# A change to a kernel

A Trainium2 kernel in raw Bass. Each change is traced through the code before it is run; then its result is given, and at the end why.

## The inputs

From the reference program:

~~~python
kernel_name = 'mk_decoder_preln_d2_seqx_r4_c4dda0'
~~~

The reference program's inputs, by name, type and shape:

~~~text
x: float32 [16, 100, 256]
ctx_1024: float32 [16, 361, 256]
mask_BxS2_ik1: int32 [16, 361]
L0_attn_ln1_g: float32 [256]
L0_attn_ln1_b: float32 [256]
L0_attn_Wq: float32 [256, 1024]
L0_attn_bq: float32 [1024]
L0_attn_Wk: float32 [256, 1024]
L0_attn_bk: float32 [1024]
L0_attn_Wv: float32 [256, 1024]
L0_attn_bv: float32 [1024]
L0_attn_Wg: float32 [256, 1024]
L0_attn_bg: float32 [1024]
L0_attn_decay_logit: float32 [16]
L0_attn_Wo: float32 [1024, 256]
L0_attn_bo: float32 [256]
L0_attn_ln2_g: float32 [256]
L0_attn_ln2_b: float32 [256]
L0_attn_W1: float32 [256, 1024]
L0_attn_b1: float32 [1024]
L0_attn_W2: float32 [1024, 256]
L0_attn_b2: float32 [256]
L0_xattn_Wq: float32 [256, 16, 64]
L0_xattn_bq: float32 [16, 64]
L0_xattn_Wk: float32 [256, 16, 64]
L0_xattn_bk: float32 [16, 64]
L0_xattn_Wv: float32 [256, 16, 64]
L0_xattn_bv: float32 [16, 64]
L0_xattn_Wo: float32 [16, 64, 256]
L0_xattn_bo: float32 [256]
L0_ffn_weight: float32 [256, 256]
L0_ffn_bias: float32 [256]
L0_ffn_delta_w: float32 [256, 8]
L0_ffn_delta_act: float32 [1]
L1_attn_W_attn: float32 [768, 256]
L1_attn_b_attn: float32 [768]
L1_attn_W_proj: float32 [256, 256]
L1_attn_b_proj: float32 [256]
L1_attn_rel_emb: float32 [32, 16]
L1_xattn_Wq: float32 [256, 256]
L1_xattn_Wk: float32 [256, 256]
L1_xattn_Wv: float32 [256, 256]
L1_ffn_w_gate: float32 [768, 256]
L1_ffn_w_up: float32 [768, 256]
L1_ffn_w_down: float32 [256, 768]
~~~

## The kernel

This version passes the check below. Parts that the changes do not touch are left out, as marked.

~~~python
from contextlib import ExitStack, contextmanager
import numpy as np
import concourse.bass as bass
from concourse import mybir
ALU = mybir.AluOpType
ACT = mybir.ActivationFunctionType
F32 = mybir.dt.float32
I32 = mybir.dt.int32
F32R = mybir.dt.float32r
AX_X = mybir.AxisListType.X
AXES_XY = mybir.AxisListType.XY
ds = bass.ds
B, T, D = 16, 100, 256
S = 361
P = 128
KD = D // P
H, DH = 16, 64
C = H * DH
KC = C // P
DH1 = D // H
G = 4
NG = B // G
N = G * T
I1 = 768
KI = I1 // P
BLOCK = 32
KS = [(k * P, min(P, S - k * P)) for k in range((S + P - 1) // P)]
NS = len(KS)
SP = S + S % 2
PI = 16
EPS = 1e-5
ROUND = 12582912.0
EXPONENT = 0x7F800000
BUCKETS, MAX_DISTANCE = 32, 128
LINE = 2 * T - 1
MASKED = -1e30
MASK_FILL = -99999.0
VECTORS = [("L0_attn_ln1_g", 2), ("L0_attn_ln1_b", 2), ("L0_attn_bq", 8), ("L0_attn_bk", 8), ("L0_attn_bv", 8),
# ... lines 39 to 44 left out
NV = _n
def vec_col(vec, name, c):
    return vec[:, COL[name] + c:COL[name] + c + 1]
class Chain:
    def __init__(self, engine, sem):
        self.engine, self.sem, self.base, self.n = engine, sem, 0, 0
    def link(self, instruction):
        instruction.then_inc(self.sem, 1)
        self.n += 1
        self.engine.wait_ge(self.sem, self.base + self.n)
    @contextmanager
    def rounds(self, i, count, per, first=0):
        before = self.base + self.n
        self.base, self.n = i * per + (before - first * per), 0
        yield
        assert self.n == per, f"a round links {self.n} ops, not {per}"
        self.base, self.n = before + count * per, 0
def decoder_kernel(nc, a, out):
    with ExitStack() as ctx:
        def sem(name):
            return ctx.enter_context(nc.semaphore(name))
        def sb(name, shape, dt=F32, scope=ctx):
            return scope.enter_context(nc.sbuf_tensor(name, shape, dt))
        bank = [ctx.enter_context(nc.psum_tensor(f"bank{k}", [P, 512], F32)) for k in range(8)]
        ident = sb("ident", [P, P])
# ... lines 70 to 82 left out
        wv1 = sb("wv1", [P, KD, D])
        wproj = sb("wproj", [P, KD, D])
        bq1 = sb("bq1", [P, 4])
        bk1 = sb("bk1", [P, 4])
# ... lines 87 to 174 left out
            relb = sb("relb", [T, 4, 4, T], scope=s)
            bproj = sb("bproj", [T, D], scope=s)
            bv1 = sb("bv1", [T, D], scope=s)
            mirror = sb("mirror", [T, T], scope=s)
            zTb = sb("zTb", [P, KD, 2 * T], scope=s)
            q1T = sb("q1T", [P, 4, 2 * T], scope=s)
            k1T = sb("k1T", [P, 4, 2 * T], scope=s)
            v1 = sb("v1", [T, 2, H, DH1 + 1], scope=s)
            s1 = sb("s1", [T, 2, H, T], scope=s)
            p1T = sb("p1T", [T, 2, H, T], scope=s)
            mx1 = sb("mx1", [T, 2, H], scope=s)
            rs1 = sb("rs1", [T, 2, H], scope=s)
            y1 = sb("y1", [T, 2, D], scope=s)
            y1T = sb("y1T", [P, 2, KD, T], scope=s)
# ... lines 189 to 207 left out
        scratch = nc.dram_tensor("line_scratch", [H, LINE], F32, kind="Internal").ap()
# ... lines 209 to 224 left out
        xa_s, xa_max, xa_exp, xa_p = sem("xa_s"), sem("xa_max"), sem("xa_exp"), sem("xa_p")
        xa_t, xa_pT, xa_av, xa_o, xa_wo, xa_x = sem("xa_t"), sem("xa_pT"), sem("xa_av"), sem("xa_o"), sem("xa_wo"), sem("xa_x")
        ff_q, ff_t, ff_c, ff_mm, ff_x = sem("ff_q"), sem("ff_t"), sem("ff_c"), sem("ff_mm"), sem("ff_x")
        a1_zb, a1_qkv, a1_sb, a1_s, a1_sub = sem("a1_zb"), sem("a1_qkv"), sem("a1_sb"), sem("a1_s"), sem("a1_sub")
        a1_exp, a1_t, a1_ca, a1_cd, a1_av = sem("a1_exp"), sem("a1_t"), sem("a1_ca"), sem("a1_cd"), sem("a1_av")
        a1_v = sem("a1_v")
        a1_y, a1_yt, a1_yc, a1_pr, a1_x, a1_ones = sem("a1_y"), sem("a1_yt"), sem("a1_yc"), sem("a1_pr"), sem("a1_x"), sem("a1_ones")
        xc_in = [sem(f"xc_in{r}") for r in range(G)]
        x1_mask = sem("x1_mask")
# ... lines 234 to 243 left out
        VEC_DMAS = len(VECTORS) + 1
        BIAS_DMAS = 4 + 8
        RAW_DMAS = 9 + 2
        prep_all = {"transposes": 0}
        def quads():
            jobs = []
            for k in range(KD):
                jobs.append([(raw_attn[:, m, k * P:(k + 1) * P], None) for m in range(4)] + [("qk", k, 0)])
            jobs.append([(raw_attn[:, 4 + m, k * P:(k + 1) * P], None) for k in range(KD) for m in range(2)] + [("v", wv1, 0)])
            jobs.append([(raw_proj[:, m, k * P:(k + 1) * P], None) for k in range(KD) for m in range(2)] + [("v", wproj, 0)])
            jobs.append([(raw_v[:, m, k * P:(k + 1) * P], None) for k in range(KD) for m in range(2)] + [("v", wvx, 0)])
            for need, raw, dst in ((1, raw_up, wup), (2, raw_gate, wgate)):
                for k in range(KD):
                    jobs.append([(raw[:, m, k * P:(k + 1) * P], None) for m in range(4)] + [("cols", dst[:, k, 0:4 * P], need)])
                jobs.append([(raw[:, 4 + m, k * P:(k + 1) * P], None) for k in range(KD) for m in range(2)] + [("tail", dst, need)])
            for i in range(3):
                jobs.append([(raw_down[:, m, (2 * i + j) * P:(2 * i + j + 1) * P], None) for j in range(2) for m in range(2)]
                            + [("down", i, 3)])
            jobs.append([(raw_ffn[:, m, k * P:(k + 1) * P], None) for k in range(KD) for m in range(2)] + [("ffn", wffn, 4)])
            return jobs
        JOBS = quads()
        SB = [[5, 6, 7, 0], [1, 2, 3, 4]]
        TURN = {1: 3 * NG + 1, 2: 4 * NG + 2, 3: 4 * NG + 3, 4: 4 * NG + 4}
        HEAD = range(H)
        TAIL = {0: H - 3, 1: H - 2, 3: H - 1}
        def item_bank(n):
            return bank[(n + 1) % 3 if n < 8 else n - 5 if n < 10 else (n - 10) % 3]
        def copied(n, odd):
            return n + 1 if n < 10 else 10 + (n - 10) // 2 + (1 if (n - 10) % 2 >= odd else 0)
        COPIED = 13
        def pair(c, e):
            return slice(e * DH, (e + 1) * DH), 2 * c + e
        @block.sync
        def _(sp):
            sp.dma_start(x[:], a["x"].rearrange("b t d -> t b d")).then_inc(x_in, 16)
            sp.dma_start(ident[:], a["identity"]).then_inc(consts_in, 16)
            sp.dma_start(onehot[:], a["bucket_onehot"]).then_inc(consts_in, 16)
            sp.dma_start(rel[0:BUCKETS, :], a["L1_attn_rel_emb"]).then_inc(consts_in, 16)
# ... lines 282 to 299 left out
            for k, dst in enumerate((bq1, bk1)):
                for j in range(4):
                    src = battn[k * D:(k + 1) * D].rearrange("(c j d) -> j d c", j=4, d=DH1)[j]
                    sp.dma_start(dst[32 * j:32 * j + DH1, :], src, allow_slow_non_contiguous=True).then_inc(bias_in, 16)
            sp.wait_ge(prep_line, 1)
            sp.dma_start(scratch, line[:]).then_inc(line_in, 16)
# ... lines 306 to 310 left out
            def load_ctx(b):
                src = a["ctx_1024"][b]
                for k, (k0, n) in enumerate(KS):
                    sp.dma_start(cx[0:n, k, :], src[..., k0:k0 + n, :] if len(src.shape) == 2 else src[:, k0:k0 + n, :]
                                 .rearrange("a s d -> s (a d)")).then_inc(cx_in, 16)
# ... lines 316 to 320 left out
            sp.wait_ge(ff_x, NG + 1)
            sp.dma_start(bproj[:], a["L1_attn_b_proj"].partition_broadcast(T)).then_inc(relb_in, 16)
            sp.dma_start(bv1[:], battn[2 * D:3 * D].partition_broadcast(T)).then_inc(relb_in, 16)
            sp.dma_start(mirror[:], a["mirror"]).then_inc(relb_in, 16)
            for j in range(4):
                src = bass.AP(tensor=scratch.tensor, offset=j * LINE, ap=[[1, T], [4 * LINE, 4], [1, T]])
                sp.dma_start(relb[:, j], src).then_inc(relb_in, 16)
            def load_1(b, r):
                src, m = a["ctx_1024"][b], a["mask_BxS2_ik1"][b]
                if len(src.shape) == 3:
                    src, m = src.rearrange("a s d -> (a s) d"), m.rearrange("a s -> (a s)")
                for k, (k0, n) in enumerate(KS):
                    sp.dma_start(xc[0:n, r, k, :], src[k0:k0 + n, :]).then_inc(xc_in[r], 16)
                sp.dma_start(mask_i[:, r, :], m.partition_broadcast(T)).then_inc(xc_in[r], 16)
# ... lines 335 to 374 left out
        def _(pe):
# ... lines 376 to 383 left out
            def transposes(banks, count):
                for k in range(KD):
                    for t in range(G):
                        mm = pe.transpose(bank[banks + k][:, t * T:(t + 1) * T], u[:, t, k * P:(k + 1) * P],
                                          ident[0:T, 0:T])
                    mm.then_inc(count, 1)
            def norm_transposes(n):
                with pe.Fori(0, NG) as g:
                    pe.wait_ge(ln_z[n], g + 1)
                    transposes(0, ln_t[n])
                    pe.wait_ge(ln_done[n], KD * g + KD)
            def all_transposes(n):
                for g in range(NG):
                    pe.wait_ge(ln_z[n], g + 1)
                    if g >= 2:
                        pe.wait_ge(ln_done[n], KD * (g - 1))
                    for k in range(KD):
                        for t in range(G):
                            mm = pe.transpose(bank[KD * (g % 2) + k][:, t * T:(t + 1) * T],
                                              z[:, G * g + t, k * P:(k + 1) * P], ident[0:T, 0:T])
                        mm.then_inc(ln_t[n], 1)
                pe.wait_ge(ln_done[n], KD * NG)
# ... lines 406 to 459 left out
            def split_matmul(o, wh, wl, mh, ml, start, stop):
                pe.matmul(o, wh, mh, start=start, stop=False)
                pe.matmul(o, wh, ml, start=False, stop=False)
                return pe.matmul(o, wl, mh, start=False, stop=stop)
            def context(k, o):
                for kt, (k0, r) in enumerate(KS):
                    mm = pe.transpose(o[:, k0:k0 + r], cx[0:r, kt, k * P:(k + 1) * P], ident[0:r, 0:r])
                mm.then_inc(xa_ct, 1)
            def transposed(b, j, first=False):
                pe.wait_ge(xa_p, H * b + j + 1)
                if j >= 2 or not first:
                    pe.wait_ge(xa_pT, H * b + j - 1)
                for kt, (k0, r) in enumerate(KS):
                    mm = pe.transpose(bank[3 + j % 2][0:r, kt * T:(kt + 1) * T], prob[:, j % 4, k0:k0 + r], ident[0:T, 0:T])
                mm.then_inc(xa_t, 1)
            def weighted(b, m, first=False):
                pe.wait_ge(xa_pT, H * b + 2 * m + 2)
                if m >= 2 or not first:
                    pe.wait_ge(xa_o, KC * b + m - 1)
                for kt, (k0, r) in enumerate(KS):
                    mm = pe.matmul(bank[5 + m % 2][:, 0:2 * T], vv[0:r, kt, m * P:(m + 1) * P], pT[0:r, m % 2, kt, :],
                                   start=(kt == 0), stop=(kt == NS - 1))
                mm.then_inc(xa_av, 1)
            def output_product(b, o=bank[7]):
                if b is not None:
                    pe.wait_ge(xa_oT, KC * b + KC)
                for m in range(KC):
                    mm = split_matmul(o[0:T, 0:D], oTh[:, m, :], oTl[:, m, :], wxoh[:, m, :], wxol[:, m, :], m == 0, m == KC - 1)
                mm.then_inc(xa_wo, 1)
            def batch(b, first, last):
                pe.wait_ge(xa_cl, KD * b + KD)
                for n in range(PI):
# ... lines 492 to 527 left out
                for h in HEAD:
# ... lines 529 to 536 left out
                    split_matmul(bank[h % 3][0:T, 0:SP], qzh[:, h, :], qzl[:, h, :], kTh[:, h // 2, :], kTl[:, h // 2, :],
                                 True, True).then_inc(xa_s, 1)
                    if h >= 3:
                        transposed(b, h - 3, first)
# ... lines 541 to 581 left out
            pe.wait_ge(relb_in, 112)
            pe.wait_ge(bias_in, 16 * BIAS_DMAS)
            pe.wait_ge(a1_ones, 1)
            with pe.Fori(0, B // 2) as i:
                for n, w in enumerate((wq1, wk1)):
                    for m in range(4):
                        for k in range(KD):
                            mm = pe.matmul(bank[2 * n + m // 2][:, (m % 2) * 2 * T:(m % 2 + 1) * 2 * T],
                                           w[:, k, m * P:(m + 1) * P], zT[:, k, ds(2 * T * i, 2 * T)],
                                           start=(k == 0), stop=(k == KD - 1))
                        if m % 2:
                            mm.then_inc(a1_qkv, 1)
                pe.wait_ge(a1_zb, i + 1)
                for p in range(2):
                    for k in range(KD):
                        mm = pe.matmul(bank[4][0:T, p * D:(p + 1) * D], zTb[:, k, p * T:(p + 1) * T], wv1[:, k, :],
                                       start=(k == 0), stop=(k == KD - 1))
                mm.then_inc(a1_qkv, 1)
                pe.wait_ge(a1_sb, 4 * i + 4)
                for p in range(2):
                    for j in range(4):
                        if p == 1 and j == 3:
                            pe.wait_ge(a1_v, i + 1)
                        for c in range(4):
                            dst = bank[SB[p][j]][0:T, c * T:(c + 1) * T]
                            pe.matmul(dst, mirror[:], relb[:, j, c, :], start=True, stop=False)
                            mm = pe.matmul(dst, q1T[32 * j:32 * j + 32, c, p * T:(p + 1) * T],
                                           k1T[32 * j:32 * j + 32, c, p * T:(p + 1) * T], start=False, stop=True)
                        mm.then_inc(a1_s, 1)
                for p in range(2):
                    for j in range(4):
                        pe.wait_ge(a1_exp, 8 * i + 4 * p + j + 1)
                        for c in range(4):
                            mm = pe.transpose(bank[SB[p][j]][0:T, c * T:(c + 1) * T], s1[:, p, 4 * j + c, :], ident[0:T, 0:T])
                        mm.then_inc(a1_t, 1)
                for p in range(2):
                    pe.wait_ge(a1_ca, 4 * i + 2 * p + 2)
                    pe.wait_ge(a1_cd, 4 * i + 2 * p + 2)
                    pe.wait_ge(a1_v, i + 1)
                    for j in range(4):
                        for c in range(4):
                            h = 4 * c + j
                            mm = pe.matmul(bank[5 + p][0:T, h * 17:(h + 1) * 17], p1T[:, p, 4 * j + c, :], v1[:, p, h, :],
                                           start=True, stop=True)
                    mm.then_inc(a1_av, 1)
                for p in range(2):
                    pe.wait_ge(a1_y, 2 * i + p + 1)
                    for k in range(KD):
                        mm = pe.transpose(bank[(7, 0)[p]][:, k * T:(k + 1) * T], y1[:, p, k * P:(k + 1) * P], ident[0:T, 0:T])
                    mm.then_inc(a1_yt, 1)
                for p in range(2):
                    pe.wait_ge(a1_yc, 2 * i + p + 1)
                    for k in range(KD):
                        mm = pe.matmul(bank[1 + p][0:T, 0:D], y1T[:, p, k, :], wproj[:, k, :], start=(k == 0), stop=(k == KD - 1))
                    mm.then_inc(a1_pr, 1)
                pe.wait_ge(a1_x, i + 1)
            all_transposes(3)
            with pe.Fori(0, NG) as g:
                for m in range(KD):
# ... lines 641 to 688 left out
            def spread(n):
                rows_n = T if n == 0 else P
                pe.wait_ge(f1_am, n + 1)
                pe.transpose(bank[7][0:1, 0:rows_n], amax[0:rows_n, 60:61], ident[0:rows_n, 0:rows_n]).then_inc(f1_amt, 1)
                pe.wait_ge(f1_sc, n + 1)
                pe.matmul(bank[7][:, 256:257], ones[0:1, :], sc[0:1, 30:31], start=True, stop=True).then_inc(f1_scb, 1)
            spread(0)
            norm_transposes(4)
# ... lines 697 to 717 left out
        def _(act):
            def deviation(turn):
                act.wait_ge(var_ready, turn)
                nc.scalar.activation(std, moments[:, :, 1], ACT.Sqrt, bias=eps[0:T, :]).then_inc(std_ready, 1)
            def column(name, c):
                return vec[:, COL[name] + c:COL[name] + c + 1]
            def norm_copies(n, first_turn, per):
                with act.Fori(0, NG) as g:
                    for r in range(per):
                        deviation(first_turn + per * g + r + 1)
                    for k in range(KD):
                        act.wait_ge(ln_t[n], KD * g + k + 1)
                        dst = zT[:, k, ds(N * g, N)]
                        if n == 0:
                            nc.scalar.activation(dst, bank[k][:, 0:N], ACT.Identity, scale=column("L0_attn_ln1_g", k),
                                                 bias=column("L0_attn_ln1_b", k)).then_inc(ln_done[n], 1)
                        else:
                            nc.scalar.copy(dst, bank[k][:, 0:N]).then_inc(ln_done[n], 1)
# ... lines 736 to 744 left out
            def all_copies(n, turn):
                act.wait_ge(var_ready, turn)
                nc.scalar.activation(std_all[:], moments_all[:, :, 1], ACT.Sqrt, bias=eps[0:T, :]).then_inc(std_ready, 1)
                for g in range(NG):
                    for k in range(KD):
                        act.wait_ge(ln_t[n], KD * g + k + 1)
                        nc.scalar.copy(zT[:, k, N * g:N * (g + 1)], bank[KD * (g % 2) + k][:, 0:N]).then_inc(ln_done[n], 1)
# ... lines 752 to 782 left out
            with act.Fori(0, NG) as g:
                for c in range(KC):
# ... lines 785 to 789 left out
                    nc.scalar.activation(gate0[:, p, :], bank[4 * p + 3][:, 0:N], ACT.Sigmoid,
                                         bias=column("L0_attn_bg", c)).then_inc(l0_g, 1)
                deviation(2 * NG + g + 1)
                for k in range(KD):
                    act.wait_ge(l0_t, KD * g + k + 1)
                    nc.scalar.activation(zT[:, k, ds(N * g, N)], bank[4 + k][:, 0:N], ACT.Identity,
                                         scale=column("L0_attn_ln2_g", k), bias=column("L0_attn_ln2_b", k)).then_inc(l0_h, 1)
                for c in range(KC):
                    act.wait_ge(l0_w1, KC * g + c + 1)
                    nc.scalar.activation(outs[:, c, :], bank[c % 4][:, 0:N], ACT.Gelu,
                                         bias=column("L0_attn_b1", c)).then_inc(l0_gelu, 1)
            all_copies(1, TURN[1])
            act.wait_ge(wx_in, 64)
# ... lines 803 to 806 left out
            act.wait_ge(xa_wl, 3)
            def probabilities(b, j, first=False):
                m = j // 2
                if j % 2 == 0 and (m >= 2 or not first):
                    act.wait_ge(xa_av, KC * b + m - 1)
                act.wait_ge(xa_t, H * b + j + 1)
                src = bank[3 + j % 2]
                half = slice((j % 2) * T, (j % 2 + 1) * T)
                nc.scalar.copy(pT[:, m % 2, 0:2, half], src[:, 0:2 * T].rearrange("p (k q) -> p k q", k=2))
                r = KS[2][1]
                nc.scalar.copy(pT[0:r, m % 2, 2, half], src[0:r, 2 * T:3 * T]).then_inc(xa_pT, 1)
            def heads_out(b, m, first=False):
                if m >= 2 or not first:
                    act.wait_ge(xa_oT, KC * b + m - 1)
                act.wait_ge(xa_av, KC * b + m + 1)
                nc.scalar.copy(pairs[:, m % 2, :], bank[5 + m % 2][:, 0:2 * T]).then_inc(xa_o, 1)
            def act_batch(b, first, last):
                if not first:
                    heads_out(b - 1, KC - 3)
                for n in range(PI):
# ... lines 827 to 829 left out
                    if n < 8:
                        nc.scalar.activation(kTh[:, n, :], o[:, 0:SP], ACT.Identity,
                                             bias=column("L0_xattn_bk", n)).then_inc(xa_act, 1)
                    elif n < 10:
                        for m in range(4):
# ... lines 835 to 880 left out
            act.wait_ge(bias_in, 16 * BIAS_DMAS)
            nc.scalar.mul(bq1[:], bq1[:], DH1 ** -0.5).then_inc(act_link, 1)
            act.wait_ge(act_link, 3)
            with act.Fori(0, B // 2) as i:
                nc.scalar.copy(zTb[:], zT[:, :, ds(2 * T * i, 2 * T)]).then_inc(a1_zb, 1)
                for p in range(2):
                    for j in range(4):
                        act.wait_ge(a1_sub, 8 * i + 4 * p + j + 1)
                        nc.scalar.activation(s1[:, p, 4 * j:4 * j + 4, :], s1[:, p, 4 * j:4 * j + 4, :],
                                             ACT.Exp).then_inc(a1_exp, 1)
                for p in range(2):
                    for j in range(2):
                        act.wait_ge(a1_t, 8 * i + 4 * p + j + 1)
                        nc.scalar.copy(p1T[:, p, 4 * j:4 * j + 4, :], bank[SB[p][j]][0:T, 0:4 * T]
                                       .rearrange("k (c q) -> k c q", c=4)).then_inc(a1_ca, 1)
                for p in range(2):
                    act.wait_ge(a1_yt, 2 * i + p + 1)
                    nc.scalar.copy(y1T[:, p], bank[(7, 0)[p]][:, 0:KD * T].rearrange("p (k q) -> p k q", k=KD))\
                        .then_inc(a1_yc, 1)
            all_copies(3, TURN[3])
            with act.Fori(0, NG) as g:
                for m in range(KD):
                    act.wait_ge(x1_q, KD * g + m + 1)
# ... lines 904 to 920 left out
            act.wait_ge(var_ready, TURN[4])
            nc.scalar.activation(std_all[:], moments_all[:, :, 1], ACT.Sqrt, bias=eps[0:T, :]).then_inc(std_ready, 1)
            with act.Fori(0, NG) as g:
                for k in range(KD):
# ... lines 925 to 931 left out
            def rounded(turn, g, col):
                part = gt[:, :, ds(N * g, N)]
                nc.scalar.activation(part, part, ACT.Identity, scale=sc[:, col:col + 1], bias=sc[:, 32:33]).then_inc(f1_r, 1)
            def sigmoid(g):
                act.wait_ge(f1_g, g + 1)
                act.wait_ge(f1_p, g + 1)
                nc.scalar.activation(tm[:, 0], gt[:, :, ds(N * g, N)], ACT.Sigmoid).then_inc(act_link, 1)
                act.wait_ge(act_link, g + 4)
                nc.scalar.activation(tm[:, 0], tm[:, 0], ACT.Identity, scale=65536.0, bias=sc[:, 32:33]).then_inc(f1_sig, 1)
            act.wait_ge(f1_ca, 2 * KI * NG)
            act.wait_ge(f1_k, 1)
# ... lines 943 to 952 left out
        def _(dve):
# ... lines 954 to 970 left out
            def all_rows(turn):
                for b in range(B):
                    ins = nc.vector.bn_stats(stats_all[:, b, :], x[:, b, :])
                link(ins)
                for b in range(B):
                    ins = nc.vector.bn_aggr(moments_all[:, b, :], stats_all[:, b, :])
                ins.then_inc(var_ready, 1)
                dve.wait_ge(std_ready, turn)
                link(nc.vector.reciprocal(rstd_all[:], std_all[:]))
            def all_normalized(group):
                for b in range(G * group, G * group + G):
                    ins = nc.vector.tensor_scalar(z[:, b, :], x[:, b, :], moments_all[:, b, 0:1], rstd_all[:, b:b + 1],
                                                  ALU.subtract, ALU.mult)
                return ins
            def row_of(tensor, g, t):
                return tensor[:, ds(G * g + t, 1), :].rearrange("p a d -> p (a d)")
            def norm(n):
                all_rows(TURN[n])
                for g in range(NG):
                    all_normalized(g).then_inc(ln_z[n], 1)
            def blocks(ap):
                return ap.rearrange("p (n e) -> p n e", e=BLOCK)
            def over(ap, n):
                return ap.unsqueeze(2).broadcast_to([ap.shape[0], n, BLOCK])
            def fp4(src, n, scale, inv, va, vb, by):
                link(nc.vector.tensor_reduce(scale, blocks(src), AX_X, ALU.max, apply_absolute_value=True))
                link(nc.vector.tensor_scalar(scale, scale, 1e-30, None, ALU.max))
                link(nc.vector.tensor_scalar(inv.bitcast(I32), scale.bitcast(I32), EXPONENT, None, ALU.bitwise_and))
                link(by())
                link(nc.vector.reciprocal(inv, scale))
                link(nc.vector.tensor_tensor(blocks(va), blocks(src), over(inv, n), ALU.mult))
                link(nc.vector.tensor_scalar(va, va, 6.0, -6.0, ALU.min, ALU.max))
                link(nc.vector.tensor_scalar(vb.bitcast(I32), va.bitcast(I32), EXPONENT, None, ALU.bitwise_and))
                link(nc.vector.tensor_scalar(vb, vb, 1.0, ROUND / 2, ALU.max, ALU.mult))
                link(nc.vector.tensor_tensor(va, va, vb, ALU.add))
                link(nc.vector.tensor_tensor(va, va, vb, ALU.subtract))
# ... lines 1007 to 1067 left out
            def rest(dst, src, high, bias=None):
                if bias is None:
                    return nc.vector.tensor_tensor(dst, src, high.bitcast(F32), ALU.subtract)
                return nc.vector.scalar_tensor_tensor(dst, src, bias, high.bitcast(F32), ALU.add, ALU.subtract)
            def normalized(b, j):
                dve.wait_ge(xa_exp, H * b + j + 1)
                link(nc.vector.reciprocal(rsum[:, j:j + 1], psum_[:, j:j + 1]))
                nc.vector.tensor_scalar(prob[:, j % 4, :], prob[:, j % 4, :], rsum[:, j:j + 1], None,
                                        ALU.mult).then_inc(xa_p, 1)
            def added(b):
                dve.wait_ge(xa_wo, b + 2)
                row = x[:, ds(b, 1), :].rearrange("p a d -> p (a d)")
                link(nc.vector.tensor_tensor(row, bank[7][0:T, 0:D], row, ALU.add))
                nc.vector.tensor_tensor(row, row, bo1[:], ALU.add).then_inc(xa_x, 1)
            def dve_batch(b, first, last):
                if not first:
                    normalized(b - 1, H - 2)
# ... lines 1085 to 1107 left out
                for h in HEAD:
# ... lines 1109 to 1111 left out
                    nc.vector.tensor_reduce(nmx[:, h:h + 1], bank[h % 3][0:T, 0:S], AX_X, ALU.max,
                                            negate=True).then_inc(xa_max, 1)
                    if not last and h in (3, 9):
                        k = h // 9
# ... lines 1116 to 1128 left out
            dve.wait_ge(xa_wo, 1)
            nc.vector.tensor_tensor(bo1[:], bank[5][0:T, 0:D], bo1[:], ALU.add).then_inc(xa_x, 1)
            dve.wait_ge(xa_x, 1)
            for k in range(KD):
# ... lines 1133 to 1142 left out
            def quantized(g):
                link(layer_norm(lambda t: row_of(x, g, t), lambda t: u[:, t, :], TURN[1] + g + 1))
                flat = u[:].rearrange("p t d -> p (t d)")
                n = G * D // BLOCK
                fp4(flat, n, fscale[:], finv[:], fa[:], fb[:],
                    lambda: nc.vector.tensor_scalar(fscale[:], finv[:], 0.25, act_scale[0:T, 0:1], ALU.mult, ALU.mult))
                nc.vector.tensor_tensor(blocks(flat), blocks(fa[:]), over(fscale[:], n), ALU.mult).then_inc(ff_q, 1)
            def products_added(g):
                for t in range(G):
                    dve.wait_ge(ff_mm, G * g + t + 1)
                    row = row_of(x, g, t)
                    link(nc.vector.tensor_tensor(row, bank[4 + t][0:T, 0:D], row, ALU.add))
                    ins = nc.vector.tensor_tensor(row, row, bffn[:], ALU.add)
                ins.then_inc(ff_x, 1)
# ... lines 1157 to 1165 left out
            dve.wait_ge(relb_in, 112)
            dve.wait_ge(a1_ones, 1)
            dve.wait_ge(act_link, 3)
            with dve.Fori(0, B // 2) as i, chain.rounds(i, B // 2, 8 + 2 * 3):
                for n, (dst, bias) in enumerate(((q1T, bq1), (k1T, bk1))):
                    for m in (0, 2):
                        dve.wait_ge(a1_qkv, 5 * i + 2 * n + m // 2 + 1)
                        nc.vector.tensor_tensor(dst[:, m:m + 2, :], bank[2 * n + m // 2][:, 0:4 * T]
                                                .rearrange("p (m q) -> p m q", m=2),
                                                bias[:, m:m + 2].unsqueeze(2).broadcast_to([P, 2, 2 * T]),
                                                ALU.add).then_inc(a1_sb, 1)
                dve.wait_ge(a1_qkv, 5 * i + 5)
                heads = lambda ap: ap.rearrange("p (h d) -> p h d", d=DH1)
                for p in range(2):
                    ins = nc.vector.tensor_tensor(v1[:, p, :, 0:DH1], heads(bank[4][0:T, p * D:(p + 1) * D]), heads(bv1[:]),
                                                  ALU.add)
                ins.then_inc(a1_v, 1)
                for p in range(2):
                    for j in range(4):
                        dve.wait_ge(a1_s, 8 * i + 4 * p + j + 1)
                        src = bank[SB[p][j]][0:T, 0:4 * T].rearrange("q (c k) -> q c k", c=4)
                        mx = mx1[:, p, 4 * j:4 * j + 4]
                        link(nc.vector.tensor_reduce(mx, src, AX_X, ALU.max))
                        nc.vector.tensor_tensor(s1[:, p, 4 * j:4 * j + 4, :], src, mx.unsqueeze(2).broadcast_to([T, 4, T]),
                                                ALU.subtract).then_inc(a1_sub, 1)
                for p in range(2):
                    for j in range(2, 4):
                        dve.wait_ge(a1_t, 8 * i + 4 * p + j + 1)
                        nc.vector.tensor_copy(p1T[:, p, 4 * j:4 * j + 4, :], bank[SB[p][j]][0:T, 0:4 * T]
                                              .rearrange("k (c q) -> k c q", c=4)).then_inc(a1_cd, 1)
                for p in range(2):
                    dve.wait_ge(a1_av, 2 * i + p + 1)
                    av = bank[5 + p][0:T, 0:H * (DH1 + 1)].rearrange("q (h e) -> q h e", h=H)
                    link(nc.vector.reciprocal(rs1[:, p], av[:, :, DH1]))
                    nc.vector.tensor_tensor(heads(y1[:, p]), av[:, :, 0:DH1], rs1[:, p].unsqueeze(2).broadcast_to([T, H, DH1]),
                                            ALU.mult).then_inc(a1_y, 1)
                for p in range(2):
                    dve.wait_ge(a1_pr, 2 * i + p + 1)
                    row = x[:, ds(2 * i + p, 1), :].rearrange("p a d -> p (a d)")
                    link(nc.vector.tensor_tensor(row, bank[1 + p][0:T, 0:D], row, ALU.add))
                    link(nc.vector.tensor_tensor(row, row, bproj[:], ALU.add))
                dve.sem_inc(a1_x, 1)
            norm(3)
            with dve.Fori(0, NG) as g, chain.rounds(g, NG, 4 * G):
                for r in range(G):
# ... lines 1211 to 1217 left out
                for r in range(G):
# ... lines 1219 to 1221 left out
                    link(nc.vector.tensor_tensor(sx[:, r, :], sx[:, r, :], mask_n[:, r, :], ALU.add))
                    nc.vector.tensor_reduce(nmx2[:, r:r + 1], sx[:, r, :], AX_X, ALU.max, negate=True).then_inc(x1_m, 1)
                for r in range(G):
                    dve.wait_ge(x1_e, G * g + r + 1)
# ... lines 1226 to 1228 left out
                    nc.vector.scalar_tensor_tensor(row, bank[2 + r % 2][0:T, 0:D], rsum2[:, r:r + 1], row, ALU.mult,
                                                   ALU.add).then_inc(x1_x, 1)
            dve.wait_ge(x1_x, B)
            def common_scale(n, rows_n, unit=1.0):
                part = (lambda r: unit) if isinstance(unit, float) else (lambda r: unit[0:r, :])
                dve.wait_ge(f1_amt, n + 1)
                link(nc.vector.tensor_reduce(sc[0:1, 31:32], bank[7][0:1, 0:rows_n], AX_X, ALU.max))
                link(nc.vector.tensor_scalar(sc[0:1, 31:32], sc[0:1, 31:32], part(1), 1.0 / 32767.0, ALU.mult, ALU.mult))
                nc.vector.tensor_scalar(sc[0:1, 30:31], sc[0:1, 31:32], 1e-12, None, ALU.max).then_inc(f1_sc, 1)
                dve.wait_ge(f1_scb, n + 1)
                link(nc.vector.tensor_copy(sc[:, n:n + 1], bank[7][:, 256:257]))
                link(nc.vector.reciprocal(sc[:, 8 + n:9 + n], sc[:, n:n + 1]))
                link(nc.vector.tensor_scalar(sc[:, 16 + n:17 + n], sc[:, 8 + n:9 + n], part(P), None, ALU.mult))
            def quantize(dst, src, mid, n):
                r = src.shape[0]
                link(nc.vector.tensor_scalar(mid, src, sc[0:r, 8 + n:9 + n], ROUND, ALU.mult, ALU.add))
                link(nc.vector.tensor_scalar(mid, mid, ROUND, 32767.0, ALU.subtract, ALU.min))
                return nc.vector.tensor_scalar(dst, mid, -32768.0, sc[0:r, n:n + 1], ALU.max, ALU.mult)
# ... lines 1247 to 1251 left out
            nc.vector.tensor_reduce(amax[0:T, 60:61], z[:].rearrange("p b d -> p (b d)"), AX_X, ALU.max,
                                    apply_absolute_value=True).then_inc(f1_am, 1)
            common_scale(0, T)
            with dve.Fori(0, NG) as g, chain.rounds(g, NG, 2):
                quantize(u[:], z[:, ds(G * g, G), :], u[:], 0).then_inc(ln_z[4], 1)
                dve.wait_ge(ln_t[4], KD * g + KD)
            def widest(src, col):
                return nc.vector.tensor_reduce(amax[:, ds(col, 1)], src, AXES_XY, ALU.max, apply_absolute_value=True)
            def all_widest(first):
                nc.vector.tensor_reduce(amax[:, 60:61], amax[:, first:first + NG], AX_X, ALU.max).then_inc(f1_am, 1)
            cols = lambda tensor, g: tensor[:, :, ds(N * g, N)]
            with dve.Fori(0, NG) as g, chain.rounds(g, NG, 1):
                dve.wait_ge(f1_ca, KI * g + KI)
                link(widest(cols(up, g), g))
            def unrounded(part):
                return nc.vector.tensor_scalar(part, part, ROUND, 32767.0, ALU.subtract, ALU.min)
# ... lines 1268 to 1280 left out
            def gate_quantized(g):
                dve.wait_ge(f1_r, g + 1)
                part = cols(gt, g)
                link(unrounded(part))
                nc.vector.tensor_scalar(part, part, -32768.0, sc[:, 2:3], ALU.max, ALU.mult).then_inc(f1_g, 1)
            def gated(g):
                part = cols(gt, g)
                dve.wait_ge(f1_sig, g + 1)
                link(nc.vector.tensor_scalar(tm[:, 0], tm[:, 0], ROUND, 0.0, ALU.subtract, ALU.max))
                nc.vector.scalar_tensor_tensor(part, tm[:, 0], 65535.0, part, ALU.min, ALU.mult).then_inc(f1_p, 1)
                dve.wait_ge(f1_p, g + 2)
                link(widest(part, g + 2 * NG))
# ... lines 1293 to 1322 left out
def bucket_table():
    distance = np.arange(LINE) - (T - 1)
    back = np.maximum(-distance, 0)
    exact = BUCKETS // 2
    far = exact + (np.log(np.maximum(back, 1) / exact) / np.log(MAX_DISTANCE / exact) * (BUCKETS - exact)).astype(np.int64)
    bucket = np.where(back < exact, back, np.minimum(far, BUCKETS - 1))
    table = np.zeros((BUCKETS + 1, LINE), np.float32)
    table[bucket, np.arange(LINE)] = 1.0
    table[BUCKETS] = np.where(distance > 0, MASKED, 0.0)
    return table
_INS = ["x", "ctx_1024", "mask_BxS2_ik1"] + ["L0_attn_" + n for n in (
# ... lines 1334 to 1338 left out
def kernel(**inputs):
# ... lines 1340 to 1349 left out
    for name, v in data.items():
        arrays[f"in_{name}_dram"] = v
        aps[name] = nc.dram_tensor(f"in_{name}_dram", v.shape, _mybir.dt.from_np(v.dtype), kind="ExternalInput").ap()
    out = nc.dram_tensor("out_dram", (B, T, D), F32, kind="ExternalOutput").ap()
# ... lines 1354 to 1357 left out
~~~

## The check

Each version is built for the chip and then run in the instruction-level simulator with its race detector on. The run must end, and the outputs must be finite and agree with the reference within bounds. A version can fail by a data race, a semaphore race, a deadlock, NaN or inf, wrong values, a read of memory that it has not written, or a refusal by the build. The simulator fills memory that was never written with NaN and refuses most reads of bytes that still belong to an earlier tile. The race detector takes semaphore waits and drains, with what follows from them, as order. Queue order serves between TensorE's matmuls and transposes, except in the row-tile case below; on another engine it does not order a compute instruction's write after an earlier compute instruction's read, whatever the distance. It also counts as data races, when nothing orders them, two engines on one PSUM bank and 32-partition quadrant, reads included; two matmuls from different row tiles of one tiling mode into one bank and quadrant; and two Pool instructions in which different Q7 cores both read or both write the same 16 partitions, the cores being counted from each operand's start partition. A wait on an engine's compute instruction covers its earlier compute instructions. Most reads of SBUF or PSUM bytes last written under another tensor's name are refused, padding included.

## Change 1, to the kernel above

~~~diff
--- before.py
+++ after.py
@@ -225,9 +225,10 @@
         xa_s, xa_max, xa_exp, xa_p = sem("xa_s"), sem("xa_max"), sem("xa_exp"), sem("xa_p")
         xa_t, xa_pT, xa_av, xa_o, xa_wo, xa_x = sem("xa_t"), sem("xa_pT"), sem("xa_av"), sem("xa_o"), sem("xa_wo"), sem("xa_x")
         ff_q, ff_t, ff_c, ff_mm, ff_x = sem("ff_q"), sem("ff_t"), sem("ff_c"), sem("ff_mm"), sem("ff_x")
-        a1_zb, a1_qkv, a1_sb, a1_s, a1_sub = sem("a1_zb"), sem("a1_qkv"), sem("a1_sb"), sem("a1_s"), sem("a1_sub")
+        a1_zb, a1_qk, a1_sb, a1_s, a1_sum, a1_max = (sem("a1_zb"), sem("a1_qk"), sem("a1_sb"), sem("a1_s"), sem("a1_sum"),
+                                                     sem("a1_max"))
         a1_exp, a1_t, a1_ca, a1_cd, a1_av = sem("a1_exp"), sem("a1_t"), sem("a1_ca"), sem("a1_cd"), sem("a1_av")
-        a1_v = sem("a1_v")
+        a1_v, a1_vm, a1_rb = sem("a1_v"), sem("a1_vm"), sem("a1_rb")
         a1_y, a1_yt, a1_yc, a1_pr, a1_x, a1_ones = sem("a1_y"), sem("a1_yt"), sem("a1_yc"), sem("a1_pr"), sem("a1_x"), sem("a1_ones")
         xc_in = [sem(f"xc_in{r}") for r in range(G)]
         x1_mask = sem("x1_mask")
@@ -262,7 +263,8 @@
             jobs.append([(raw_ffn[:, m, k * P:(k + 1) * P], None) for k in range(KD) for m in range(2)] + [("ffn", wffn, 4)])
             return jobs
         JOBS = quads()
-        SB = [[5, 6, 7, 0], [1, 2, 3, 4]]
+        PAIRS, SETS = B // 2, range(8)
+        SB, TB = [7, 4, 2, 3, 0, 1, 5, 6], [7, 4, 5, 6, 7, 4, 5, 6]
         TURN = {1: 3 * NG + 1, 2: 4 * NG + 2, 3: 4 * NG + 3, 4: 4 * NG + 4}
         HEAD = range(H)
         TAIL = {0: H - 3, 1: H - 2, 3: H - 1}
@@ -582,59 +584,83 @@
             pe.wait_ge(relb_in, 112)
             pe.wait_ge(bias_in, 16 * BIAS_DMAS)
             pe.wait_ge(a1_ones, 1)
-            with pe.Fori(0, B // 2) as i:
+            for j in range(4):
+                mm = pe.matmul(bank[j][0:T, 0:4 * T], mirror[:], relb[:, j].rearrange("q c k -> q (c k)"), start=True, stop=True)
+            mm.then_inc(a1_rb, 1)
+            pe.wait_ge(a1_sb, 1)
+            def queries_keys(i, first=False):
                 for n, w in enumerate((wq1, wk1)):
                     for m in range(4):
+                        r = 2 * n + m // 2
+                        if m % 2 == 0 and not first:
+                            pe.wait_ge(a1_sum, 8 * i - 8 + r + 3)
                         for k in range(KD):
-                            mm = pe.matmul(bank[2 * n + m // 2][:, (m % 2) * 2 * T:(m % 2 + 1) * 2 * T],
+                            mm = pe.matmul(bank[SB[r + 2]][:, (m % 2) * 2 * T:(m % 2 + 1) * 2 * T],
                                            w[:, k, m * P:(m + 1) * P], zT[:, k, ds(2 * T * i, 2 * T)],
                                            start=(k == 0), stop=(k == KD - 1))
                         if m % 2:
-                            mm.then_inc(a1_qkv, 1)
+                            mm.then_inc(a1_qk, 1)
+            def values(i):
                 pe.wait_ge(a1_zb, i + 1)
                 for p in range(2):
                     for k in range(KD):
-                        mm = pe.matmul(bank[4][0:T, p * D:(p + 1) * D], zTb[:, k, p * T:(p + 1) * T], wv1[:, k, :],
+                        mm = pe.matmul(bank[2][0:T, p * D:(p + 1) * D], zTb[:, k, p * T:(p + 1) * T], wv1[:, k, :],
                                        start=(k == 0), stop=(k == KD - 1))
-                mm.then_inc(a1_qkv, 1)
-                pe.wait_ge(a1_sb, 4 * i + 4)
+                mm.then_inc(a1_vm, 1)
+            def two_batches(i, last):
+                for n in SETS:
+                    p, j = divmod(n, 4)
+                    if n == 2:
+                        pe.wait_ge(a1_v, i + 1)
+                    if n == 6:
+                        pe.wait_ge(a1_x, 2 * i + 1)
+                    for c in range(4):
+                        mm = pe.matmul(bank[SB[n]][0:T, c * T:(c + 1) * T], q1T[32 * j:32 * j + 32, c, p * T:(p + 1) * T],
+                                       k1T[32 * j:32 * j + 32, c, p * T:(p + 1) * T], start=True, stop=True)
+                    mm.then_inc(a1_s, 1)
+                if not last:
+                    queries_keys(i + 1)
+                for n in SETS:
+                    p, j = divmod(n, 4)
+                    pe.wait_ge(a1_exp, 8 * i + n + 1)
+                    if n in (2, 3):
+                        pe.wait_ge(a1_sum, 8 * i + n + 5)
+                    if n >= 4:
+                        pe.wait_ge((a1_ca, a1_cd)[n % 2], 4 * i + (n - 4) // 2 + 1)
+                    for c in range(4):
+                        mm = pe.transpose(bank[TB[n]][0:T, c * T:(c + 1) * T], s1[:, p, 4 * j + c, :], ident[0:T, 0:T])
+                    mm.then_inc(a1_t, 1)
+                pe.wait_ge(a1_ca, 4 * i + 4)
+                pe.wait_ge(a1_cd, 4 * i + 4)
+                if not last:
+                    pe.wait_ge(a1_sb, 4 * i + 9)
                 for p in range(2):
-                    for j in range(4):
-                        if p == 1 and j == 3:
-                            pe.wait_ge(a1_v, i + 1)
-                        for c in range(4):
-                            dst = bank[SB[p][j]][0:T, c * T:(c + 1) * T]
-                            pe.matmul(dst, mirror[:], relb[:, j, c, :], start=True, stop=False)
-                            mm = pe.matmul(dst, q1T[32 * j:32 * j + 32, c, p * T:(p + 1) * T],
-                                           k1T[32 * j:32 * j + 32, c, p * T:(p + 1) * T], start=False, stop=True)
-                        mm.then_inc(a1_s, 1)
-                for p in range(2):
-                    for j in range(4):
-                        pe.wait_ge(a1_exp, 8 * i + 4 * p + j + 1)
-                        for c in range(4):
-                            mm = pe.transpose(bank[SB[p][j]][0:T, c * T:(c + 1) * T], s1[:, p, 4 * j + c, :], ident[0:T, 0:T])
-                        mm.then_inc(a1_t, 1)
-                for p in range(2):
-                    pe.wait_ge(a1_ca, 4 * i + 2 * p + 2)
-                    pe.wait_ge(a1_cd, 4 * i + 2 * p + 2)
-                    pe.wait_ge(a1_v, i + 1)
                     for j in range(4):
                         for c in range(4):
                             h = 4 * c + j
-                            mm = pe.matmul(bank[5 + p][0:T, h * 17:(h + 1) * 17], p1T[:, p, 4 * j + c, :], v1[:, p, h, :],
+                            mm = pe.matmul(bank[p][0:T, h * 17:(h + 1) * 17], p1T[:, p, 4 * j + c, :], v1[:, p, h, :],
                                            start=True, stop=True)
                     mm.then_inc(a1_av, 1)
+                if not last:
+                    values(i + 1)
                 for p in range(2):
                     pe.wait_ge(a1_y, 2 * i + p + 1)
                     for k in range(KD):
-                        mm = pe.transpose(bank[(7, 0)[p]][:, k * T:(k + 1) * T], y1[:, p, k * P:(k + 1) * P], ident[0:T, 0:T])
-                    mm.then_inc(a1_yt, 1)
+                        mm = pe.transpose(bank[3][:, (2 * p + k) * T:(2 * p + k + 1) * T], y1[:, p, k * P:(k + 1) * P],
+                                          ident[0:T, 0:T])
+                mm.then_inc(a1_yt, 1)
+                pe.wait_ge(a1_yc, i + 1)
                 for p in range(2):
-                    pe.wait_ge(a1_yc, 2 * i + p + 1)
                     for k in range(KD):
-                        mm = pe.matmul(bank[1 + p][0:T, 0:D], y1T[:, p, k, :], wproj[:, k, :], start=(k == 0), stop=(k == KD - 1))
+                        mm = pe.matmul(bank[5 + p][0:T, 0:D], y1T[:, p, k, :], wproj[:, k, :], start=(k == 0), stop=(k == KD - 1))
                     mm.then_inc(a1_pr, 1)
-                pe.wait_ge(a1_x, i + 1)
+            queries_keys(0, True)
+            pe.wait_ge(a1_sb, 5)
+            values(0)
+            with pe.Fori(0, PAIRS - 1) as i:
+                two_batches(i, False)
+            two_batches(PAIRS - 1, True)
+            pe.wait_ge(a1_x, B + 1)
             all_transposes(3)
             with pe.Fori(0, NG) as g:
                 for m in range(KD):
@@ -881,22 +907,45 @@
             act.wait_ge(bias_in, 16 * BIAS_DMAS)
             nc.scalar.mul(bq1[:], bq1[:], DH1 ** -0.5).then_inc(act_link, 1)
             act.wait_ge(act_link, 3)
-            with act.Fori(0, B // 2) as i:
+            act.wait_ge(a1_rb, 1)
+            for j in range(4):
+                ins = nc.scalar.copy(relb[:, j].rearrange("q c k -> q (c k)"), bank[j][0:T, 0:4 * T])
+            ins.then_inc(a1_sb, 1)
+            def queries_keys_out(i, r):
+                dst, bias = ((q1T, bq1), (k1T, bk1))[r // 2]
+                act.wait_ge(a1_qk, 4 * i + r + 1)
+                for m in range(2):
+                    c = 2 * (r % 2) + m
+                    ins = nc.scalar.activation(dst[:, c, :], bank[SB[r + 2]][:, m * 2 * T:(m + 1) * 2 * T], ACT.Identity,
+                                               bias=bias[:, c:c + 1])
+                ins.then_inc(a1_sb, 1)
+            def features(i):
                 nc.scalar.copy(zTb[:], zT[:, :, ds(2 * T * i, 2 * T)]).then_inc(a1_zb, 1)
-                for p in range(2):
-                    for j in range(4):
-                        act.wait_ge(a1_sub, 8 * i + 4 * p + j + 1)
-                        nc.scalar.activation(s1[:, p, 4 * j:4 * j + 4, :], s1[:, p, 4 * j:4 * j + 4, :],
-                                             ACT.Exp).then_inc(a1_exp, 1)
-                for p in range(2):
-                    for j in range(2):
-                        act.wait_ge(a1_t, 8 * i + 4 * p + j + 1)
-                        nc.scalar.copy(p1T[:, p, 4 * j:4 * j + 4, :], bank[SB[p][j]][0:T, 0:4 * T]
-                                       .rearrange("k (c q) -> k c q", c=4)).then_inc(a1_ca, 1)
-                for p in range(2):
-                    act.wait_ge(a1_yt, 2 * i + p + 1)
-                    nc.scalar.copy(y1T[:, p], bank[(7, 0)[p]][:, 0:KD * T].rearrange("p (k q) -> p k q", k=KD))\
-                        .then_inc(a1_yc, 1)
+            def act_two_batches(i, last):
+                for n in SETS:
+                    p, j = divmod(n, 4)
+                    act.wait_ge(a1_max, 8 * i + n + 1)
+                    for h in range(4 * j, 4 * j + 4):
+                        ins = nc.scalar.activation(s1[:, p, h, :], s1[:, p, h, :], ACT.Exp, bias=mx1[:, p, h:h + 1])
+                    ins.then_inc(a1_exp, 1)
+                    if not last and n in (3, 5, 6, 7):
+                        queries_keys_out(i + 1, (n - 2) // 2 if n < 6 else n - 4)
+                if not last:
+                    act.wait_ge(a1_vm, i + 1)
+                    features(i + 1)
+                for n in SETS[::2]:
+                    p, j = divmod(n, 4)
+                    act.wait_ge(a1_t, 8 * i + n + 1)
+                    nc.scalar.copy(p1T[:, p, 4 * j:4 * j + 4, :], bank[TB[n]][0:T, 0:4 * T]
+                                   .rearrange("k (c q) -> k c q", c=4)).then_inc(a1_ca, 1)
+                act.wait_ge(a1_yt, i + 1)
+                nc.scalar.copy(y1T[:].rearrange("p b k q -> p (b k q)"), bank[3][:, 0:2 * KD * T]).then_inc(a1_yc, 1)
+            for r in range(4):
+                queries_keys_out(0, r)
+            features(0)
+            with act.Fori(0, PAIRS - 1) as i:
+                act_two_batches(i, False)
+            act_two_batches(PAIRS - 1, True)
             all_copies(3, TURN[3])
             with act.Fori(0, NG) as g:
                 for m in range(KD):
@@ -1166,45 +1215,50 @@
             dve.wait_ge(relb_in, 112)
             dve.wait_ge(a1_ones, 1)
             dve.wait_ge(act_link, 3)
-            with dve.Fori(0, B // 2) as i, chain.rounds(i, B // 2, 8 + 2 * 3):
-                for n, (dst, bias) in enumerate(((q1T, bq1), (k1T, bk1))):
-                    for m in (0, 2):
-                        dve.wait_ge(a1_qkv, 5 * i + 2 * n + m // 2 + 1)
-                        nc.vector.tensor_tensor(dst[:, m:m + 2, :], bank[2 * n + m // 2][:, 0:4 * T]
-                                                .rearrange("p (m q) -> p m q", m=2),
-                                                bias[:, m:m + 2].unsqueeze(2).broadcast_to([P, 2, 2 * T]),
-                                                ALU.add).then_inc(a1_sb, 1)
-                dve.wait_ge(a1_qkv, 5 * i + 5)
-                heads = lambda ap: ap.rearrange("p (h d) -> p h d", d=DH1)
+            heads = lambda ap: ap.rearrange("p (h d) -> p h d", d=DH1)
+            def values_out(i):
+                dve.wait_ge(a1_vm, i + 1)
                 for p in range(2):
-                    ins = nc.vector.tensor_tensor(v1[:, p, :, 0:DH1], heads(bank[4][0:T, p * D:(p + 1) * D]), heads(bv1[:]),
+                    ins = nc.vector.tensor_tensor(v1[:, p, :, 0:DH1], heads(bank[2][0:T, p * D:(p + 1) * D]), heads(bv1[:]),
                                                   ALU.add)
                 ins.then_inc(a1_v, 1)
-                for p in range(2):
-                    for j in range(4):
-                        dve.wait_ge(a1_s, 8 * i + 4 * p + j + 1)
-                        src = bank[SB[p][j]][0:T, 0:4 * T].rearrange("q (c k) -> q c k", c=4)
-                        mx = mx1[:, p, 4 * j:4 * j + 4]
-                        link(nc.vector.tensor_reduce(mx, src, AX_X, ALU.max))
-                        nc.vector.tensor_tensor(s1[:, p, 4 * j:4 * j + 4, :], src, mx.unsqueeze(2).broadcast_to([T, 4, T]),
-                                                ALU.subtract).then_inc(a1_sub, 1)
-                for p in range(2):
-                    for j in range(2, 4):
-                        dve.wait_ge(a1_t, 8 * i + 4 * p + j + 1)
-                        nc.vector.tensor_copy(p1T[:, p, 4 * j:4 * j + 4, :], bank[SB[p][j]][0:T, 0:4 * T]
-                                              .rearrange("k (c q) -> k c q", c=4)).then_inc(a1_cd, 1)
+            def dve_two_batches(i, last):
+                for n in range(len(SETS) + 1):
+                    if n < len(SETS):
+                        p, j = divmod(n, 4)
+                        dve.wait_ge(a1_s, 8 * i + n + 1)
+                        nc.vector.tensor_tensor(s1[:, p, 4 * j:4 * j + 4, :], bank[SB[n]][0:T, 0:4 * T]
+                                                .rearrange("q (c k) -> q c k", c=4), relb[:, j], ALU.add).then_inc(a1_sum, 1)
+                    if n:
+                        p, j = divmod(n - 1, 4)
+                        dve.wait_ge(a1_sum, 8 * i + n)
+                        nc.vector.tensor_reduce(mx1[:, p, 4 * j:4 * j + 4], s1[:, p, 4 * j:4 * j + 4, :], AX_X, ALU.max,
+                                                negate=True).then_inc(a1_max, 1)
+                for n in SETS[1::2]:
+                    p, j = divmod(n, 4)
+                    dve.wait_ge(a1_t, 8 * i + n + 1)
+                    nc.vector.tensor_copy(p1T[:, p, 4 * j:4 * j + 4, :], bank[TB[n]][0:T, 0:4 * T]
+                                          .rearrange("k (c q) -> k c q", c=4)).then_inc(a1_cd, 1)
                 for p in range(2):
                     dve.wait_ge(a1_av, 2 * i + p + 1)
-                    av = bank[5 + p][0:T, 0:H * (DH1 + 1)].rearrange("q (h e) -> q h e", h=H)
+                    av = bank[p][0:T, 0:H * (DH1 + 1)].rearrange("q (h e) -> q h e", h=H)
                     link(nc.vector.reciprocal(rs1[:, p], av[:, :, DH1]))
                     nc.vector.tensor_tensor(heads(y1[:, p]), av[:, :, 0:DH1], rs1[:, p].unsqueeze(2).broadcast_to([T, H, DH1]),
                                             ALU.mult).then_inc(a1_y, 1)
+                if not last:
+                    values_out(i + 1)
                 for p in range(2):
                     dve.wait_ge(a1_pr, 2 * i + p + 1)
                     row = x[:, ds(2 * i + p, 1), :].rearrange("p a d -> p (a d)")
-                    link(nc.vector.tensor_tensor(row, bank[1 + p][0:T, 0:D], row, ALU.add))
-                    link(nc.vector.tensor_tensor(row, row, bproj[:], ALU.add))
-                dve.sem_inc(a1_x, 1)
+                    link(nc.vector.tensor_tensor(row, bank[5 + p][0:T, 0:D], row, ALU.add))
+                    nc.vector.tensor_tensor(row, row, bproj[:], ALU.add).then_inc(a1_x, 1)
+            dve.sem_inc(a1_x, 1)
+            dve.wait_ge(a1_sb, 1)
+            values_out(0)
+            with dve.Fori(0, PAIRS - 1) as i, chain.rounds(i, PAIRS - 1, 4):
+                dve_two_batches(i, False)
+            dve_two_batches(PAIRS - 1, True)
+            dve.wait_ge(a1_x, B + 1)
             norm(3)
             with dve.Fori(0, NG) as g, chain.rounds(g, NG, 4 * G):
                 for r in range(G):
~~~

### Trace

1. Hunks in order.
- Semaphores: a1_qkv, a1_sub go; a1_qk, a1_sum, a1_max, a1_vm, a1_rb come.
- Constants: PAIRS=8, SB=[7,4,2,3,0,1,5,6], TB=[7,4,5,6,7,4,5,6].
- PE: mirror·relb once into banks 0–3; queries_keys into SB[r+2]=banks 2,3,0,1; values into bank 2; scores into SB[n] without the mirror matmul; transposes into TB[n]; AV into banks 0,1; y transposes into bank 3; projection into banks 5,6.
- ACT: relb copied back from banks 0–3; q1T/k1T written with bias; Exp per head with bias mx1; p1T for even n; one y1T copy.
- DVE: values_out; score plus relb into s1; negated max; p1T for odd n; a1_x per row plus one initial increment.

2. Legality. The mirror matmul writes 400 columns, within one bank; Exp and Identity take [T,1] and [P,1] biases; each DVE instruction has at most one PSUM input. Three more semaphores; no SBUF growth. Chain: per round 2 reciprocal links plus 2 add links, 4, matching `chain.rounds(i, PAIRS - 1, 4)`.

3. Counts. a1_sb: 1 after the relb copy, 5 after pair 0's q/k, 4i+9 after pair i+1's; waits 1, 5, 4i+9 fit. a1_x: 1+2 per pair; 17=B+1 at the end; `a1_x, 2*i+1` is all rows through pair i−1. a1_sum wait in queries_keys(i+1): 8i+r+3, meaning set r+2, which is the bank SB[r+2] being overwritten. Transposes n=2,3 wait 8i+7, 8i+8: sets 6,7, banks 5,6. For i=6: a1_sb 33, a1_sum 51..54; all reachable.

4. Prologue. PE mirror matmuls read relb after `relb_in, 112`; ACT rewrites relb after `a1_rb, 1`; PE reuses banks 0–3 after `a1_sb, 1`; DVE reads relb after `dve.wait_ge(a1_sb, 1)`. values(0) overwrites bank 2 after `a1_sb, 5`. State of banks before this block lies in left-out lines. These accesses are ordered by printed waits.

5. Deadlock? ACT round 0: Exp 0–3 need a1_max 1–4, from scores only. queries_keys_out(1,0) after n=3 needs a1_qk 5: PE needs a1_sum 3, available. r=1 after n=5, r=2 after n=6, r=3 after n=7 need a1_sum 4,5,6. DVE's sums need only a1_s, and score n=6 needs a1_x≥1, given by `sem_inc`. AV needs a1_sb 9, produced before ACT's p1T copies. features(1) waits a1_vm 1, already met; values(1) then waits a1_zb 2. No cycle.

6. q1T/k1T rewritten by ACT while scores read them? `act.wait_ge(a1_qk, ...)` is on PE matmuls after all eight score sets; a wait covers the earlier ones. Scores i+1 read after `a1_sb, 4*i+9`. Ordered both ways.

7. Row tiles in the score loop. Operands `q1T[32*j:32*j+32]` give row tile j, K=32. The old code opened each dst with a full `mirror` matmul; that is gone. Sets 0..7 go to banks 7,4,2,3,0,1,5,6, all different, and the four c of a set share row tile j. So no two 32-row tiles share a bank within a pair. Across pairs each bank keeps the same n, hence the same j. The Trainium skill, "PSUM — Partial Sum Buffer", warns about different row tiles of one tiling mode in one bank. Neighbours in other modes: score n=3 (row tile 96, bank 3) of pair i+1 follows the y transposes into bank 3, ordered by `a1_yc, i+1`. Score n=4,5 into banks 0,1 follow AV, whose DVE reads are covered by `a1_y`. Score n=2 waits a1_v. Scores n=0,1 into banks 7,4 follow `a1_ca`/`a1_cd` 4i+4. Each has a semaphore path.

8. Transposes n=0,1 into banks 7,4: a1_exp n+1 follows a1_max, which follows a1_sum n+1, DVE's read of that bank. n≥4 waits ca/cd count 4i+(n−4)//2+1: n=4 ca+1 (copy of n=0, bank 7), n=5 cd+1 (n=1, bank 4), n=6 ca+2 (n=2, bank 5), n=7 cd+2 (n=3, bank 6). Matches TB. Projection into 5,6 comes after ca/cd 4i+4.

9. AV into banks 0,1 after ACT's q/k reads: `a1_sb, 4*i+9`; last pair: sum reads of sets 4,5 covered through a1_exp 8. v1 read after `a1_v` at n=2. values(i+1) into bank 2 and y transposes into bank 3 are behind the same a1_sb wait. values_out(i+1) writes v1 after a1_vm i+2, which follows AV i on PE. Bank 2 read by DVE while PE writes bank 3: distinct banks.

10. s1 and mx1 across pairs. DVE writes s1 set n of pair i+1 after a1_s, a PE instruction later than transposes i, which waited a1_exp. mx1 writes likewise follow ACT's Exp reads through that path. DVE's max read of s1 precedes ACT's in-place Exp via a1_max. p1T copies of pair i+1 follow a1_t, later than AV i. zTb: `a1_vm, i+1` covers values(i). zTb write after write on ACT is ordered through zb→vm. y1: written after a1_av i+1, later than y transposes i. y1T: written after a1_yt i+1, later than projection i.

11. rs1 on DVE: reciprocal pair i+1 writes rs1[:,p] after pair i's multiply read it; PE waited a1_y on that multiply, and DVE waits a1_av afterwards. Ordered transitively. x rows: the second add no longer links, but norm(3) is behind `dve.wait_ge(a1_x, B + 1)`; rows differ per pair.

12. ACT q1T write after write across pairs: a1_sb → PE → a1_qk orders it. bq1 read after `act_link, 3`; bk1 after bias_in. all_copies(3) rewrites zT after ln_t, which follows PE's `a1_x, B+1`; ACT's features(7) read of zT is covered via a1_zb→values(7)→ln_t. all_transposes into banks 0–3: ACT's bank 3 read covered by a1_yc, DVE's by a1_x 17.

13. Semaphore race? a1_x: the sequencer `sem_inc` then DVE instruction increments. PE's wait for 1 could be met by a later increment only if that one came first; it depends on projection, after that wait. Earlier users of a1_x: none printed. Other semaphores keep a single incrementing engine; a1_sb is now ACT only. At a1_x≥1 nothing is signalled that banks 5,6 need: step 4's earlier state is behind left-out lines and PE's chain through a1_v, a DVE instruction preceding score n=6, covers DVE's prior work.

14. Values. relb now holds mirrorᵀ·relb, the former addend, layout [q, c, k] per j. mx1 is −max, Exp(s+bias) equals the former subtract. y1T flat index (b·2+k)·T matches `(2*p+k)*T`. AV columns h·17 unchanged. start=True on each c clears bits only, and no group accumulates across it; q/k groups run k inside m, in sequence.

15. Weighing. No certain fault was found. The riskiest new access is ACT reading banks 2,3,0,1 for pair i+1 between score reads and AV/values writes, closed by `pe.wait_ge(a1_sum, 8 * i - 8 + r + 3)` and `pe.wait_ge(a1_sb, 4 * i + 9)`. Next is the K=32 score matmuls without a full-array opener, closed by distinct banks in step 7. The version is expected to pass.

Verdict before the run: it passes the check (chance of passing: 80 in 100).

### Result

The version passed the check.

## Why change 1 passed

A near version failed with a data race:

~~~text
PsumBankConflict: PSUM bank conflict (core 0): Activation READ(bank3) and the earlier PE WRITE(bank3) both use PSUM bank 3, partitions 0-31, and nothing orders them: the earlier instruction is PE instruction #5003 and engine Activation is only synchronized with PE instructions through #5001.
Prior Instruction I-2221 :  PE Matmult out=[dt.float32@bank3_set+300:[[512, 128], [1, 100]]] in=[dt.float32@ident_set:[[128, 100], [1, 100]], dt.float32@y1_set+384:[[512, 100], [1, 128]]] start_tensor_calc=True stop_tensor_calc=True is_transpose=True tile_size=(128, 128) tile_position=(0, 0)  update:S[a1_yt]++1
[cut]
~~~

From that version to this one:

~~~diff
--- before.py
+++ after.py
@@ -649,7 +649,7 @@
                         mm = pe.transpose(bank[3][:, (2 * p + k) * T:(2 * p + k + 1) * T], y1[:, p, k * P:(k + 1) * P],
                                           ident[0:T, 0:T])
-                    mm.then_inc(a1_yt, 1)
+                mm.then_inc(a1_yt, 1)
+                pe.wait_ge(a1_yc, i + 1)
                 for p in range(2):
-                    pe.wait_ge(a1_yc, 2 * i + p + 1)
                     for k in range(KD):
                         mm = pe.matmul(bank[5 + p][0:T, 0:D], y1T[:, p, k, :], wproj[:, k, :], start=(k == 0), stop=(k == KD - 1))
@@ -939,8 +939,6 @@
                     nc.scalar.copy(p1T[:, p, 4 * j:4 * j + 4, :], bank[TB[n]][0:T, 0:4 * T]
                                    .rearrange("k (c q) -> k c q", c=4)).then_inc(a1_ca, 1)
-                for p in range(2):
-                    act.wait_ge(a1_yt, 2 * i + p + 1)
-                    nc.scalar.copy(y1T[:, p], bank[3][:, p * KD * T:(p + 1) * KD * T].rearrange("p (k q) -> p k q", k=KD))\
-                        .then_inc(a1_yc, 1)
+                act.wait_ge(a1_yt, i + 1)
+                nc.scalar.copy(y1T[:].rearrange("p b k q -> p (b k q)"), bank[3][:, 0:2 * KD * T]).then_inc(a1_yc, 1)
             for r in range(4):
                 queries_keys_out(0, r)
~~~

The tightest place is bank 3. The change packs all four y transposes into it, at columns `(2 * p + k) * T`, 0 to 400. The kernel before the change gave each p its own bank, `bank[(7, 0)[p]]`, so per-p signalling was safe there.

The rule is in the check and in the Trainium skill, "PSUM — Partial Sum Buffer": two engines may not use one bank and quadrant unordered, even on disjoint columns.

The near version incremented a1_yt once per p. ACT copied columns 0 to 200 after `act.wait_ge(a1_yt, 2 * i + p + 1)` while PE could still be writing columns 200 to 400. The message names I-2221, writing `bank3_set+300` from `y1_set+384`. That is p=1, k=1: (2+1)·100 = 300 and 256+128 = 384. ACT was synchronized through #5001, likely p=0's last transpose, two before #5003.

This version puts `mm.then_inc(a1_yt, 1)` after the p loop, on the fourth transpose. The single copy behind `act.wait_ge(a1_yt, i + 1)` therefore follows all four writes. `pe.wait_ge(a1_yc, i + 1)` holds the projection and the next pair's score set 3, also in bank 3, until that copy ends. A chip run: not run.

The trace in hindsight. Steps 7 to 10 decided the forecast by giving most bank reuses (7 to 9) and several SBUF tile reuses (10) a printed wait; the counts recompute (a1_sb 33, a1_sum 51 to 54, a1_x 17). The trace did not ask whether ACT's read of bank 3 could overlap the p=1 transposes: step 10 cites a1_yt only for rewriting y1T, step 14 checks only the layout of y1T, and step 15 ranked other accesses as riskiest. Steps 4 and 13 rested on left-out lines for the earlier bank state, step 12 for the `act_link, 3` count. The simulator pass settles those doubts and the row-tile question of step 7 for the check, not for the chip.

To carry over. When a change packs PE outputs that had separate PSUM banks into column ranges of one bank, check that the reader's wait covers the last PE write into that bank before the read, and that PE's next write there waits for the read.
